# A change to a kernel

A Trainium2 kernel in Tile for eight cores. Each change is traced through the code before it is run; then its result is given, and at the end why.

## The inputs

From the reference program:

~~~python
kernel_name = 'mk_vit_tower_d1_tok_img512_r4_c966cf'
~~~

The reference program's inputs, by name, type and shape, before any split over the cores:

~~~text
x: bfloat16 [64, 3, 224, 224]
L0_tok_W: bfloat16 [128, 2352]
L0_tok_b: bfloat16 [128]
L0_tok_class_token: bfloat16 [1, 128]
L0_tok_pos_embed: bfloat16 [65, 128]
L0_attn_Wq: bfloat16 [128, 128]
L0_attn_bq: bfloat16 [128]
L0_attn_Wk: bfloat16 [128, 128]
L0_attn_bk: bfloat16 [128]
L0_attn_Wv: bfloat16 [128, 128]
L0_attn_bv: bfloat16 [128]
L0_attn_Wo: bfloat16 [128, 128]
L0_attn_bo: bfloat16 [128]
L0_ffn_ln_scale: bfloat16 [128]
L0_ffn_ln_bias: bfloat16 [128]
L0_ffn_shared_in_w: bfloat16 [512, 128]
L0_ffn_shared_out_w: bfloat16 [128, 256]
L0_ffn_shared_out_b: bfloat16 [128]
L0_ffn_expert_in_w: bfloat16 [512, 128]
L0_ffn_expert_out_weight: bfloat16 [8, 128, 256]
L0_ffn_expert_out_bias: bfloat16 [8, 128]
L0_ffn_group_gate_w: bfloat16 [2, 128]
L0_ffn_expert_gate_w: bfloat16 [8, 128]
L0_ffn_group_bias: bfloat16 [2]
L0_ffn_expert_bias: bfloat16 [8]
~~~

## The kernel

This version passes the check below. Lines that stand in the diff are not repeated here, as marked.

~~~python
from concourse import mybir
import concourse.bass as bass
BF = mybir.dt.bfloat16
F32 = mybir.dt.float32
ALU = mybir.AluOpType
ACT = mybir.ActivationFunctionType
AX = mybir.AxisListType
LN_EPS = 1e-5
NI = 4
NW = 2
SEQ = 65
L = NI * SEQ
NP = NI * 64
H = NI // 2
def input_shard_spec():
    return {"x": (("core_a", "core_b", "hbm"), None, None, None)}
def kernel(tc, ins, outs):
    nc = tc.nc
    x = ins["x"]
    out = outs[0]
    V, S, G, T = nc.vector, nc.scalar, nc.gpsimd, nc.tensor
    with tc.sbuf_pool(name="const", bufs=1) as cp, \
            tc.sbuf_pool(name="work", bufs=2) as wp, \
# ... lines 24 to 37 stand in the diff
                with tc.tile_critical(name=f"loadx{w}{hf}", done={(sem, 16 * 3 * H): [xt[w][hf]]}):
                    for j in range(H):
                        for c in range(3):
                            nc.sync.dma_start(
                                out=xt[w][hf][64 * hf + 14 * c:64 * hf + 14 * (c + 1), j, :].rearrange("p (a b) -> p a b", a=8),
                                in_=x[w * NI + hf * H + j, c].rearrange("(a p e) w -> p a (e w)", a=8, e=2)).then_inc(sem, 16)
        ones = cp.tile([128, 128], BF, name="ones")
        V.memset(ones[:], 1.0)
        wz = cp.tile([128, 512], BF, name="wz")
        V.memset(wz[:].bitcast(F32), 0.0)
        vec = cp.tile([32, 128], BF, name="vec")
        V.memset(vec[:], 0.0)
        V.memset(W[:, 2352:3584].bitcast(F32), 0.0)
        V.memset(W[:, 3584 + 2352:].bitcast(F32), 0.0)
        ident = cp.tile([128, 128], BF, name="ident")
        G.memset(ident[:], 0.0)
        G.affine_select(out=ident[:], in_=ident[:], compare_op=ALU.not_equal, fill=1.0, base=0,
                        pattern=[[-1, 128]], channel_multiplier=1)
        wu = ptok.tile([128, 512], F32, name="wu", tag="tok0")
        for k in range(9):
            T.matmul(wu[:], lhsT=ones[:], rhs=wz[:], start=True, stop=True)
        S.preload_act_table_set("natural_log_exp_and_others")
        onem = cp.tile([128, 128], BF, name="onem")
        V.memset(onem[:], 1.0 / 128)
        onem32 = cp.tile([128, 128], F32, name="onem32")
        V.memset(onem32[:], 1.0 / 128)
        cmat = cp.tile([128, 128], BF, name="cmat")
        V.tensor_sub(cmat[:], ident[:], onem[:])
        cmat32 = cp.tile([128, 128], F32, name="cmat32")
        V.tensor_copy(cmat32[:], cmat[:])
        b16 = cp.tile([128, 8, 16], BF, name="b16")
        G.affine_select(out=b16[:], in_=ones[:].rearrange("p (a b) -> p a b", a=8), compare_op=ALU.is_ge, fill=0.0,
                        base=0, pattern=[[-16, 8], [0, 16]], channel_multiplier=1)
        G.affine_select(out=b16[:], in_=b16[:], compare_op=ALU.is_ge, fill=0.0,
                        base=15, pattern=[[16, 8], [0, 16]], channel_multiplier=-1)
        parm = cp.tile([128, 2], F32, name="parm")
        for p in range(2):
            V.reduce_sum(parm[:, p:p + 1], b16[:, p::2, 0], axis=AX.X)
        id64 = cp.tile([128, 64], BF, name="id64")
        V.tensor_add(id64[:], ident[:, 0:64], ident[:, 64:128])
        halfo = cp.tile([128, 2, 65], BF, name="halfo")
        V.memset(halfo[:], 0.0)
        V.memset(halfo[0:64, 0, :], 1.0)
        V.memset(halfo[64:128, 1, :], 1.0)
        oexp = cp.tile([65, 2, 2, 16], BF, name="oexp")
        V.memset(oexp[:], 0.0)
        for p in range(2):
            V.memset(oexp[:, p, p, :], 1.0)
        thr = cp.tile([128, 4, 4], F32, name="thr")
        V.memset(thr[:], -1e-37)
        G.affine_select(out=thr[:], in_=thr[:], compare_op=ALU.is_gt,
                        fill=0.0, base=0, pattern=[[1, 4], [-1, 4]], channel_multiplier=0)
        epsc = cp.tile([128, 3], F32, name="epsc")
        V.memset(epsc[:, 0:1], LN_EPS)
        V.memset(epsc[:, 1:2], LN_EPS * LN_EPS / (1.0 + LN_EPS))
        V.memset(epsc[:, 2:3], 1e-6)
        ones32 = cp.tile([1, 128], F32, name="ones32")
        V.memset(ones32[:], 1.0)
        pe = cp.tile([65, 128], BF, name="pe")
        wqkvo = cp.tile([128, 4, 128], BF, name="wqkvo")
        grow = cp.tile([1, 10], BF, name="grow")
        vec2 = cp.tile([32, 128], BF, name="vec2")
        V.memset(vec2[:], 0.0)
        G.dma_start(out=pe[:], in_=ins["L0_tok_pos_embed"][:, :])
        G.dma_start(out=vec[0:1, :], in_=ins["L0_tok_b"][:].unsqueeze(0))
        G.dma_start(out=vec[1:2, :], in_=ins["L0_tok_class_token"][:, :])
        for r, n in enumerate(["L0_attn_bq", "L0_attn_bk", "L0_attn_bv", "L0_attn_bo"]):
            G.dma_start(out=vec[2 + r:3 + r, :], in_=ins[n][:].unsqueeze(0))
        for r, n in enumerate(["L0_attn_Wq", "L0_attn_Wk", "L0_attn_Wv", "L0_attn_Wo"]):
            G.dma_start(out=wqkvo[:, r, :], in_=ins[n][:, :])
        for r, n in enumerate(["L0_ffn_ln_scale", "L0_ffn_ln_bias"]):
            G.dma_start(out=vec2[r:r + 1, :], in_=ins[n][:].unsqueeze(0))
        G.dma_start(out=vec2[2:4, :], in_=ins["L0_ffn_group_gate_w"][:, :])
        G.dma_start(out=vec2[4:12, :], in_=ins["L0_ffn_expert_gate_w"][:, :])
        G.dma_start(out=grow[:, 0:2], in_=ins["L0_ffn_group_bias"][:].unsqueeze(0))
        G.dma_start(out=grow[:, 2:10], in_=ins["L0_ffn_expert_bias"][:].unsqueeze(0))
        vex = [cp.tile([65, 2, NI, 4, 2, 16], BF, name=f"vex{w}") for w in range(NW)]
        for w in range(NW):
            V.memset(vex[w][:].rearrange("s p i r a d -> s (p i r a d)").bitcast(F32), 0.0)
        win = cp.tile([128, 2, 4, 128], BF, name="win")
        nc.sync.dma_start(out=win[:, 1], in_=ins["L0_ffn_expert_in_w"].rearrange("(a p) c -> p a c", p=128))
        nc.sync.dma_start(out=win[:, 0], in_=ins["L0_ffn_shared_in_w"].rearrange("(a p) c -> p a c", p=128))
        wex = cp.tile([128, 8, 256], BF, name="wex")
        nc.sync.dma_start(out=wex[:], in_=ins["L0_ffn_expert_out_weight"].rearrange("e c k -> c e k"))
        wso = cp.tile([128, 256], BF, name="wso")
        nc.sync.dma_start(out=wso[:], in_=ins["L0_ffn_shared_out_w"][:, :])
        eb = cp.tile([9, 128], BF, name="eb")
        G.dma_start(out=eb[0:8, :], in_=ins["L0_ffn_expert_out_bias"][:, :])
        G.dma_start(out=eb[8:9, :], in_=ins["L0_ffn_shared_out_b"][:].unsqueeze(0))
        hT = [cp.tile([128, NI, SEQ], F32, name=f"hT{w}") for w in range(NW)]
        hb = [cp.tile([128, NI, SEQ], BF, name=f"hb{w}") for w in range(NW)]
        hcb = [cp.tile([128, NI, SEQ], F32, name=f"hcb{w}") for w in range(NW)]
        hc2 = [cp.tile([128, NP + (NI * NW if w == NW - 1 else 0)], F32, name=f"hc2{w}") for w in range(NW)]
        h2 = [cp.tile([128, NP + (NI * NW if w == NW - 1 else 0)], BF, name=f"h2{w}") for w in range(NW)]
        qcm = cp.tile([128, 8], BF, name="qcm")
        cnt = []
        for w in range(NW):
            c_ = cp.tile([128, 3, 9], BF, name=f"cnt{w}")
            V.memset(c_[:, :, 8:9], 1.0)
            cnt.append(c_)
        mine = cp.tile([128, 5, 128], BF, name="mine")
        V.memset(mine[:, 4, :], 0.0)
        every = cp.tile([128, 8, 5, 128], BF, name="every")
        with tc.manual_schedule(engines={mybir.EngineType.PE}):
            V.tensor_copy(W[:, 3584:3584 + 2352], W[:, 0:2352])
# ... lines 143 to 150 stand in the diff
                    S.copy(WT[:, g * 8:(g + 1) * 8, :], pt[:])
                else:
                    V.tensor_copy(WT[:, g * 8:(g + 1) * 8, :], pt[:])
            def tokens(w, chunk):
                tps = [ptok.tile([128, H, 64], F32, name=f"tok{hf}", tag=f"tok{hf}") for hf in range(2)]
                xv = [xt[w][hf][64 * hf:64 * hf + 42].rearrange("p i (a e x j) -> p i a e x j", a=8, e=2, x=8) for hf in range(2)]
                for s in range(56):
                    for hf in range(2):
                        T.matmul(tps[hf][:].rearrange("p i (a x) -> p i a x", a=8), lhsT=WT[64 * hf:64 * hf + 42, s, :],
                                 rhs=xv[hf][:, :, :, s // 28, :, s % 28], start=s == 0, stop=s == 55)
                    if (s + 1) % chunk == 0 and s != 55:
                        yield
                tokens_out(w, tps)
                yield
            def tokens_out(w, tps):
                for dst in (hb[w], hT[w]):
# ... lines 167 to 172 stand in the diff
            T.transpose(pv[:, 0:32], vec[:, :], ident[0:32, 0:32])
            colf = cp.tile([128, 32], F32, name="colf")
            V.tensor_copy(colf[:], pv[:, 0:32])
            pv2 = sml([128, 66], BF, "pv2")
            T.transpose(pv2[:, 0:65], pe[:, :], ident[0:65, 0:65])
            peT = cp.tile([128, 65], BF, name="peT")
            V.tensor_copy(peT[:], pv2[:, 0:65])
            ccol = cp.tile([128, 1], F32, name="ccol")
            V.tensor_mul(ccol[:], colf[:, 1:2], peT[:, 0:1])
            for w in range(NW):
                V.tensor_copy(hb[w][:, :, 0], ccol[:].broadcast_to([128, NI]))
                G.tensor_copy(hT[w][:, :, 0], ccol[:].broadcast_to([128, NI]))
            next(tokA)
            wT = cp.tile([128, 4, 128], BF, name="wT")
            pt = sml([128, 4, 128], BF, "ptq")
            for r in range(4):
                T.transpose(pt[:, r, :], wqkvo[:, r, :], ident[:])
            S.copy(wT[:], pt[:, 0:4, :])
            def prep():
                bvb = cp.tile([128, 2], BF, name="bvb")
                V.tensor_copy(bvb[:, 0:1], colf[:, 4:5])
                pb = sml([128, 16], F32, "pb")
                T.matmul(pb[:, 0:1], lhsT=wT[:, 3, :], rhs=bvb[:, 0:1], start=True, stop=True)
                V.tensor_add(bo2[:], pb[:, 0:1], colf[:, 5:6])
                wm = cp.tile([128, 1], F32, name="wm")
                V.reduce_sum(wm[:], wT[:, 3, :], axis=AX.X)
                V.tensor_scalar_mul(wm[:], wm[:], -1.0 / 128)
                wc = cp.tile([128, 128], F32, name="wc")
                V.tensor_scalar_add(wc[:], wT[:, 3, :], wm[:])
                V.tensor_copy(woc[:, 0, :], wc[:])
                V.tensor_sub(woc[:, 1, :], wc[:], woc[:, 0, :])
                yield
                cb = sml([128, 16], F32, "cb")
                T.matmul(cb[:, 0:1], lhsT=cmat32[:], rhs=bo2[:], start=True, stop=True)
                V.tensor_copy(cbo[:], cb[:, 0:1])
                yield
                pw = sml([128, 32], BF, "pw")
                T.transpose(pw[:], vec2[:, :], ident[0:32, 0:32])
                V.tensor_copy(col2[:], pw[:])
                V.tensor_scalar_mul(ls2[:], col2[:, 0:1], (1.0 + LN_EPS) ** -0.5)
                V.tensor_scalar_mul(gT32[:], col2[:, 2:12], ls2[:])
                pg = sml([1, 10], F32, "pg")
                T.matmul(pg[:], lhsT=col2[:, 1:2], rhs=col2[:, 2:12], start=True, stop=True)
                V.tensor_add(grow32[:], pg[:], grow[:])
                yield
            bo2 = cp.tile([128, 1], F32, name="bo2")
            woc = cp.tile([128, 2, 128], BF, name="woc")
            cbo = cp.tile([128, 1], F32, name="cbo")
            col2 = cp.tile([128, 32], F32, name="col2")
# ... lines 222 to 320 stand in the diff
                                 start=p == 0, stop=p == 1, tile_position=(0, 32 * r), skip_group_check=True)
                for i in range(NI):
                    for p in range(2):
# ... lines 324 to 344 stand in the diff
                                       in1=hT[w][:, :, 0], op0=ALU.add, op1=ALU.add)
            def ffn(w):
                last = w == NW - 1
# ... lines 348 to 354 stand in the diff
                S.activation(rs2[:], va2[:], ACT.Ln, bias=epsc[:, 1:2])
                e_ = S.activation(rs2[:], rs2[:], ACT.Exp, scale=-0.5)
                if last:
                    with tc.issue_after(e_.ins if hasattr(e_, "ins") else e_):
                        S.preload_act_table_set("exp_and_others")
                V.tensor_mul(rs2[:], hc2[w][:], rs2[:])
                fl = wp.tile([128, M], BF, name="fl")
                V.tensor_scalar(fl[:], rs2[:], ls2[:], col2[:, 1:2], op0=ALU.mult, op1=ALU.add)
                tt = [(slice(0, NP, 2), 128), (slice(1, NP, 2), 128)]
# ... lines 364 to 402 stand in the diff
                V.tensor_tensor(ind[:, :, 1], lgs[:, :, 1], lgs[:, :, 0], ALU.is_gt)
                m1 = wp.tile([128, nt, 2], F32, name="m1")
                V.tensor_reduce(m1[:], ev, axis=AX.X, op=ALU.max)
                ex = wp.tile([128, nt, 2, 4], F32, name="ex")
                V.tensor_sub(ex[:], ev, m1[:].unsqueeze(3).broadcast_to([128, nt, 2, 4]))
                S.activation(ex[:], ex[:], ACT.Exp)
                rank = wp.tile([128, nt * 2, 4], F32, name="rank")
                gm = wp.tile([128, nt * 2, 4, 4], F32, name="gm")
                ec = wp.tile([128, nt * 2, 4], F32, name="ec")
                G.tensor_copy(ec[:].rearrange("p (t g) e -> p t g e", g=2), ev)
                ej = ec[:].unsqueeze(2).broadcast_to([128, nt * 2, 4, 4])
                ei = ec[:].unsqueeze(3).broadcast_to([128, nt * 2, 4, 4])
                G.tensor_sub(gm[:], ej, ei)
                V.tensor_tensor(gm[:], gm[:], thr[:].unsqueeze(1).broadcast_to([128, nt * 2, 4, 4]), ALU.is_gt)
                V.tensor_reduce(rank[:], gm[:], axis=AX.X, op=ALU.add)
                cw = cnt[w]
                indb = ind[:].unsqueeze(3).broadcast_to([128, nt, 2, 4])
                rk4 = rank[:].rearrange("p (t g) e -> p t g e", g=2)
# ... lines 421 to 427 stand in the diff
                d = wp.tile([128, nt], F32, name="d")
                V.scalar_tensor_tensor(out=d[:], in0=zd[:, 0], scalar=1e-8, in1=zd[:, 1], op0=ALU.mult, op1=ALU.add)
# ... lines 430 to 463 stand in the diff
                        T.matmul(f[0:m], lhsT=gg[0][:, kc, sl], rhs=soT[:, kc, :], start=False, stop=False)
                    for e in range(8):
                        T.matmul(f[0:m], lhsT=ident[0:m, 0:m], rhs=prs[t][0:m, e, :], start=False, stop=e == 7)
                    dst = mine[0:m, 4, :] if t == 2 else mine[:, 2 * w + t, :]
                    if t % 2:
                        V.tensor_copy(dst, f[0:m])
                    else:
                        S.copy(dst, f[0:m])
                    yield
            winT = cp.tile([128, 8, 128], BF, name="winT")
# ... lines 474 to 481 stand in the diff
                    V.tensor_scalar_mul(winT[:, 4 * u + 2:4 * u + 4], pt[:, 2:4], 0.5)
# ... lines 483 to 516 stand in the diff
            cc.wait_inc(recv, 16, acquire=[every[:]])
        ov = out.rearrange("(r b) s c -> r b s c", r=8)
        for w in range(NW):
            for i in range(NI):
                b = w * NI + i
                (nc.sync if b % 2 else S).dma_start(
                    out=ov[:, b, 1:65, :].rearrange("r (p e) c -> p r (e c)", e=2),
                    in_=every[32 * i:32 * i + 32, :, 2 * w:2 * w + 2, :].rearrange("p r a c -> p r (a c)"))
        nc.sync.dma_start(out=ov[:, :, 0, :].rearrange("r b c -> b r c"), in_=every[0:8, :, 4, :])
~~~

## The check

Each version is built for the chip and then run in the instruction-level simulator with its race detector on. The run must end, and the outputs must be finite and agree with the reference within bounds. A version can fail by a data race, a semaphore race, a deadlock, NaN or inf, wrong values, a read of memory that it has not written, or a refusal by the build. The simulator fills memory that was never written with NaN and refuses most reads of bytes that still belong to an earlier tile. Tile gives a tile its slot at its first write; tiles of one tag take their slots in the order in which the code first writes them, while other ready work may be reordered; a deadlock over slots is found when the kernel is built.

## Change 1, to the kernel above

~~~diff
--- before.py
+++ after.py
@@ -24,14 +24,14 @@
             tc.psum_pool(name="ptok", bufs=1) as ptok, \
             tc.psum_pool(name="pwa", bufs=3) as pwa, \
             tc.psum_pool(name="pwb", bufs=3) as pwb:
-        cur = [0]
-        def sml(shape, dt, name):
-            return (pwa, pwb)[cur[0]].tile(shape, dt, name=name, tag="m")
+        def sml(shape, dt, name, w=0):
+            return (pwa, pwb)[w].tile(shape, dt, name=name, tag="m")
+        def tk(shape, dt, name, k):
+            return ptok.tile(shape, dt, name=name, tag=f"tok{k}")
         W = cp.tile([128, 128 * 56], BF, name="W")
-        lsem = [tc.alloc_semaphore(f"load{k}") for k in range(5)]
-        with tc.tile_critical(name="loadw", done={(lsem[4], 16): [W]}):
-            nc.sync.dma_start(out=W[:, :2352], in_=ins["L0_tok_W"][:, :]).then_inc(lsem[4], 16)
+        nc.sync.dma_start(out=W[:, :2352], in_=ins["L0_tok_W"][:, :])
         xt = [[cp.tile([128, H, 3584], BF, name=f"xt{w}{hf}") for hf in range(2)] for w in range(NW)]
+        lsem = [tc.alloc_semaphore(f"load{k}") for k in range(4)]
         for w in range(NW):
             for hf in range(2):
                 sem = lsem[2 * w + hf]
@@ -143,8 +143,7 @@
             WT = cp.tile([128, 56, 128], BF, name="WT")
             Wv = W[:].rearrange("p (m s) -> p m s", s=56)
             for g in range(7):
-                cur[0] = g % 2
-                pt = sml([128, 8, 128], BF, "pt")
+                pt = sml([128, 8, 128], BF, "pt", g % 2)
                 for u in range(8):
                     T.transpose(pt[:, u, :], Wv[:, :, g * 8 + u], ident[:])
                 if g % 2:
@@ -167,6 +166,7 @@
                     for hf in range(2):
                         V.scalar_tensor_tensor(out=dst[:, hf * H:(hf + 1) * H, 1:65], in0=tps[hf][:], scalar=colf[:, 0:1],
                                                in1=peT[:, 1:65].unsqueeze(1).broadcast_to([128, H, 64]), op0=ALU.add, op1=ALU.mult)
+            npair = NI // 2
             tokA = tokens(0, 28)
             next(tokA)
             pv = sml([128, 96], BF, "pv")
@@ -222,99 +222,106 @@
             ls2 = cp.tile([128, 1], F32, name="ls2")
             gT32 = cp.tile([128, 10], F32, name="gT32")
             grow32 = cp.tile([1, 10], F32, name="grow32")
+            def flat(t):
+                return t[:].rearrange("p i s -> p (i s)")
             def attention(w):
-                last = w == NW - 1
-                hbf = hb[w][:].rearrange("p i s -> p (i s)")
-                hc = sml([128, L], F32, "hc")
+                hbf = flat(hb[w])
+                hc = sml([128, L], F32, "hc", w)
                 T.matmul(hc[:], lhsT=cmat[:], rhs=hbf, start=True, stop=True)
                 yield
                 sq = wp.tile([128, L], BF, name="sq")
                 S.square(sq[:], hc[:])
-                va = sml([128, L], F32, "va")
+                va = sml([128, L], F32, "va", w)
                 T.matmul(va[:], lhsT=onem[:], rhs=sq[:], start=True, stop=True)
                 yield
                 rstd = wp.tile([128, L], F32, name="rstd")
                 S.activation(rstd[:], va[:], ACT.Ln, bias=epsc[:, 0:1])
                 S.activation(rstd[:], rstd[:], ACT.Exp, scale=-0.5)
                 xn = wp.tile([128, NI, SEQ], BF, name="xn")
-                xnf = xn[:].rearrange("p i s -> p (i s)")
+                xnf = flat(xn)
                 V.tensor_mul(xnf, hc[:], rstd[:])
-                kp = sml([128, L], F32, "kp")
+                kp = sml([128, L], F32, "kp", w)
                 T.matmul(kp[:], lhsT=wT[:, 1, :], rhs=xnf, start=True, stop=True)
+                qp = sml([128, L], F32, "qp", w)
+                T.matmul(qp[:], lhsT=wT[:, 0, :], rhs=xnf, start=True, stop=True)
+                yield
                 kr = wp.tile([128, NI, SEQ], BF, name="kr")
-                krf = kr[:].rearrange("p i s -> p (i s)")
+                krf = flat(kr)
                 V.tensor_scalar(krf, kp[:], colf[:, 3:4], 0.0, op0=ALU.add, op1=ALU.max)
-                qp = sml([128, L], F32, "qp")
-                T.matmul(qp[:], lhsT=wT[:, 0, :], rhs=xnf, start=True, stop=True)
-                qr = wp.tile([128, L], BF, name="qr")
-                S.activation(qr[:], qp[:], ACT.Relu, bias=colf[:, 2:3])
-                yield
-                ks = sml([128, L], F32, "ks")
-                T.matmul(ks[:], lhsT=b16[:].rearrange("p a b -> p (a b)"), rhs=krf, start=True, stop=True)
-                vp = sml([65, NI, 4, 2, 16], F32, "vp")
+                qr = wp.tile([128, NI, SEQ], BF, name="qr")
+                S.activation(flat(qr), qp[:], ACT.Relu, bias=colf[:, 2:3])
+                vp = sml([65, NI, 4, 2, 16], F32, "vp", w)
                 for i in range(NI):
                     T.matmul(vp[:, i].rearrange("p r a d -> p (r a d)"), lhsT=xn[:, i, :], rhs=wT[:, 2, :], start=True, stop=True)
-                yield
-                hcp = sml([128, L], F32, "hcp")
-                T.matmul(hcp[:], lhsT=cmat32[:], rhs=hT[w][:].rearrange("p i s -> p (i s)"), start=True, stop=True)
-                V.tensor_scalar_add(hcb[w][:].rearrange("p i s -> p (i s)"), hcp[:], cbo[:])
-                rk = wp.tile([128, L], F32, name="rk")
-                S.activation(rk[:], ks[:], ACT.Ln, bias=epsc[:, 2:3])
-                S.activation(rk[:], rk[:], ACT.Exp, scale=-1.0)
+                ks = sml([128, L], F32, "ks", w)
+                T.matmul(ks[:], lhsT=b16[:].rearrange("p a b -> p (a b)"), rhs=krf, start=True, stop=True)
+                kq = tk([128, npair, 4, 2], F32, "kq", 0)
+                for i in range(NI):
+                    pr, hf = divmod(i, 2)
+                    T.matmul(kq[64 * hf:64 * hf + 64, pr].rearrange("q r a -> q (r a)"), lhsT=kr[:, i, 1:65], rhs=b16[:, :, 0],
+                             start=True, stop=True)
                 kx = wp.tile([128, 2, NI, SEQ], BF, name="kx")
                 for p in range(2):
                     V.tensor_scalar_mul(kx[:, p].rearrange("p i s -> p (i s)"), krf, parm[:, p:p + 1])
-                q = wp.tile([128, NI, SEQ], BF, name="q")
-                qf = q[:].rearrange("p i s -> p (i s)")
-                V.tensor_mul(qf, qr[:], rk[:])
+                rk = wp.tile([128, NI, SEQ], F32, name="rk")
+                S.activation(flat(rk), ks[:], ACT.Ln, bias=epsc[:, 2:3])
+                S.activation(flat(rk), flat(rk), ACT.Exp, scale=-1.0)
+                rkq = wp.tile([128, npair, 4, 2], F32, name="rkq")
+                V.tensor_scalar_add(rkq[:], kq[:], 1e-6)
+                V.reciprocal(rkq[:], rkq[:])
+                for p in range(2):
+                    S.copy(vex[w][:, p, :, :, p, :], vp[:, :, :, p, :])
+                yield
+                ngs = []
+                for r in range(4):
+                    s1 = tk([128, npair, 2, SEQ], F32, "s1", (r + 1) % 2)
+                    for i in range(NI):
+                        pr, hf = divmod(i, 2)
+                        T.matmul(s1[64 * hf:64 * hf + 64, pr], lhsT=qr[32 * r:32 * r + 32, i, 1:65],
+                                 rhs=kx[32 * r:32 * r + 32, :, i, :], start=True, stop=True)
+                    ngr = wp.tile([128, npair, 2], F32, name=f"ngr{r}")
+                    V.tensor_reduce(ngr[:], s1[:], axis=AX.X, op=ALU.max, negate=True)
+                    ngm = wp.tile([128, npair, 2], BF, name=f"ngm{r}")
+                    V.tensor_mul(ngm[:], ngr[:], rkq[:, :, r, :])
+                    ngs.append(ngm)
+                    if r == 1:
+                        yield
+                yield
                 qx = wp.tile([128, NI, 2, 64], BF, name="qx")
                 for p in range(2):
-                    V.tensor_scalar_mul(qx[:, :, p, :], q[:, :, 1:65], parm[:, p:p + 1])
-                for p in range(2):
-                    V.tensor_copy(vex[w][:, p, :, :, p, :], vp[:, :, :, p, :])
+                    V.scalar_tensor_tensor(out=qx[:, :, p, :], in0=qr[:, :, 1:65], scalar=parm[:, p:p + 1], in1=rk[:, :, 1:65],
+                                           op0=ALU.mult, op1=ALU.mult)
                 if w == 0:
-                    V.tensor_mul(qcm[:], b16[:, :, 0], q[:, 0, 0:1].broadcast_to([128, 8]))
-                npair = NI // 2
-                ngs = []
-                for r in range(4):
-                    s1 = sml([128, npair, 2, SEQ], F32, "s1")
-                    for i in range(NI):
-                        pr, hf = divmod(i, 2)
-                        T.matmul(s1[64 * hf:64 * hf + 64, pr], lhsT=q[32 * r:32 * r + 32, i, 1:65],
-                                 rhs=kx[32 * r:32 * r + 32, :, i, :], start=True, stop=True)
-                    ngm = wp.tile([128, npair, 2], BF, name=f"ngm{r}")
-                    V.tensor_reduce(ngm[:], s1[:], axis=AX.X, op=ALU.max, negate=True)
-                    ngs.append(ngm)
-                yield
-                c1 = sml([8, NI, SEQ], F32, "c1")
+                    qc = wp.tile([128, 1], F32, name="qc")
+                    V.tensor_mul(qc[:], qr[:, 0, 0:1], rk[:, 0, 0:1])
+                    V.tensor_mul(qcm[:], b16[:, :, 0], qc[:].broadcast_to([128, 8]))
+                P = wp.tile([65, 4, 2, NI, SEQ], BF, name="P")
+                c1 = sml([8, NI, SEQ], F32, "c1", w)
                 T.matmul(c1[:].rearrange("h i s -> h (i s)"), lhsT=qcm[:], rhs=krf, start=True, stop=True)
                 ngc = wp.tile([8, NI], BF, name="ngc")
                 V.tensor_reduce(ngc[:], c1[:], axis=AX.X, op=ALU.max, negate=True)
-                P = wp.tile([65, 4, 2, NI, SEQ], BF, name="P")
-                sts = []
                 for r in range(4):
-                    st = sml([65, NI, 2, 64], F32, "st")
-                    sts.append(st)
+                    st = sml([65, NI, 2, 64], F32, "st", w)
                     for i in range(NI):
                         T.matmul(st[:, i], lhsT=kr[32 * r:32 * r + 32, i, :], rhs=qx[32 * r:32 * r + 32, i],
                                  start=i == 0, stop=False, skip_group_check=True)
-                yield
-                for r in range(4):
                     for i in range(NI):
                         pr, a = divmod(i, 2)
-                        T.matmul(sts[r][:, 2 * pr:2 * pr + 2, a, :], lhsT=ngs[r][:, pr, a:a + 1].broadcast_to([128, SEQ]),
+                        T.matmul(st[:, 2 * pr:2 * pr + 2, a, :], lhsT=ngs[r][:, pr, a:a + 1].broadcast_to([128, SEQ]),
                                  rhs=ident[:].rearrange("p (h q) -> p h q", h=2), start=False, stop=i == NI - 1,
                                  skip_group_check=True)
-                    S.activation(P[:, r, :, :, 1:65], sts[r][:].rearrange("s i a q -> s a i q"), ACT.Exp)
-                    yield
-                sc = sml([65, NI, 8], F32, "sc")
+                    S.activation(P[:, r, :, :, 1:65], st[:].rearrange("s i a q -> s a i q"), ACT.Exp)
+                    if r == 1:
+                        yield
+                sc = tk([65, NI, 8], F32, "sc", 0)
                 for i in range(NI):
                     T.matmul(sc[:, i, :], lhsT=kr[:, i, :], rhs=qcm[:], start=True, stop=False, skip_group_check=True)
-                    T.matmul(sc[:, i, :], lhsT=ngc[:, i:i + 1].broadcast_to([8, SEQ]), rhs=ident[0:8, 0:8], start=False, stop=True, skip_group_check=True)
+                    T.matmul(sc[:, i, :], lhsT=ngc[:, i:i + 1].broadcast_to([8, SEQ]), rhs=ident[0:8, 0:8], start=False, stop=True,
+                             skip_group_check=True)
                 S.activation(P[:, :, :, :, 0].rearrange("s r a i -> s (r a) i"), sc[:].rearrange("s i h -> s h i"), ACT.Exp)
                 yield
-                den = sml([128, NI, SEQ], F32, "den")
-                av = sml([128, NI, SEQ], F32, "av")
+                den = sml([128, NI, SEQ], F32, "den", w)
+                av = sml([128, NI, SEQ], F32, "av", w)
                 for p in range(2):
                     for r in range(4):
                         T.matmul(den[32 * r:32 * r + 32], lhsT=oexp[:, p].rearrange("s a d -> s (a d)"), rhs=P[:, r, p],
@@ -324,21 +331,27 @@
                         for r in range(4):
                             T.matmul(av[32 * r:32 * r + 32, i, :], lhsT=vex[w][:, p, i, r].rearrange("s a d -> s (a d)"), rhs=P[:, r, p, i, :],
                                      start=p == 0, stop=p == 1, tile_position=(0, 32 * r), skip_group_check=True)
+                hcp = sml([128, L], F32, "hcp", w)
+                T.matmul(hcp[:], lhsT=cmat32[:], rhs=flat(hT[w]), start=True, stop=True)
+                S.activation(flat(hcb[w]), hcp[:], ACT.Identity, bias=cbo[:])
                 yield
                 rd = wp.tile([128, L], F32, name="rd")
-                S.activation(rd[:], den[:].rearrange("p i s -> p (i s)"), ACT.Ln)
+                S.activation(rd[:], flat(den), ACT.Ln)
                 S.activation(rd[:], rd[:], ACT.Exp, scale=-1.0)
                 at = wp.tile([128, NI, SEQ], BF, name="at")
-                atf = at[:].rearrange("p i s -> p (i s)")
-                V.tensor_mul(atf, av[:].rearrange("p i s -> p (i s)"), rd[:])
-                opc = sml([128, NI, SEQ], F32, "opc")
+                V.tensor_mul(flat(at), flat(av), rd[:])
+                opc = sml([128, NI, SEQ], F32, "opc", w)
                 for k in range(2):
-                    T.matmul(opc[:].rearrange("p i s -> p (i s)"), lhsT=woc[:, k, :], rhs=atf, start=k == 0, stop=k == 1)
-                op = sml([128, NI, SEQ], F32, "op")
-                T.matmul(op[:].rearrange("p i s -> p (i s)"), lhsT=wT[:, 3, :], rhs=atf, start=True, stop=True)
-                yield
+                    T.matmul(flat(opc), lhsT=woc[:, k, :], rhs=flat(at), start=k == 0, stop=k == 1)
+                op = sml([128, NI, SEQ], F32, "op", w)
+                T.matmul(flat(op), lhsT=wT[:, 3, :], rhs=flat(at), start=True, stop=True)
+                yield
+                last = w == NW - 1
+                if last:
+                    V.tensor_add(hc2[w][:, NP + w * NI:NP + (w + 1) * NI], opc[:, :, 0], hcb[w][:, :, 0])
                 V.tensor_add(hc2[w][:, 0:NP].rearrange("p (i s) -> p i s", i=NI), opc[:, :, 1:65], hcb[w][:, :, 1:65])
-                V.tensor_add(hc2[NW - 1][:, NP + w * NI:NP + (w + 1) * NI], opc[:, :, 0], hcb[w][:, :, 0])
+                if not last:
+                    V.tensor_add(hc2[NW - 1][:, NP + w * NI:NP + (w + 1) * NI], opc[:, :, 0], hcb[w][:, :, 0])
                 V.scalar_tensor_tensor(out=h2[w][:, 0:NP].rearrange("p (i s) -> p i s", i=NI), in0=op[:, :, 1:65], scalar=bo2[:],
                                        in1=hT[w][:, :, 1:65], op0=ALU.add, op1=ALU.add)
                 V.scalar_tensor_tensor(out=h2[NW - 1][:, NP + w * NI:NP + (w + 1) * NI], in0=op[:, :, 0], scalar=bo2[:],
@@ -348,7 +361,7 @@
                 M = NP + (NI * NW if last else 0)
                 sq2 = wp.tile([128, M], F32, name="sq2")
                 S.square(sq2[:], hc2[w][:])
-                va2 = sml([128, M], F32, "va2")
+                va2 = sml([128, M], F32, "va2", w)
                 T.matmul(va2[:], lhsT=onem32[:], rhs=sq2[:], start=True, stop=True)
                 yield
                 rs2 = wp.tile([128, M], F32, name="rs2")
@@ -364,39 +377,35 @@
                 if last:
                     tt.append((slice(NP, M), NI * NW))
                 nt = len(tt)
-                lg = sml([128, 3, 10], F32, "lg")
+                lg = tk([128, 3, 10], F32, "lg", 0)
                 if last:
                     V.memset(lg[:, 2, :], 0.0)
-                gg = [None, None]
-                def swiglu(u):
-                    g_ = wp.tile([128, 2, M], BF, name=f"g{u}")
-                    for j in range(2):
-                        yield
-                        a = sml([128, M], F32, "a")
-                        T.matmul(a[:], lhsT=winT[:, 4 * u + j, :], rhs=fl[:], start=True, stop=True)
-                        b = sml([128, M], F32, "b")
-                        T.matmul(b[:], lhsT=winT[:, 4 * u + 2 + j, :], rhs=fl[:], start=True, stop=True)
-                        th = wp.tile([128, M], F32, name="th")
-                        sg = wp.tile([128, M], BF, name="sg")
-                        ab = wp.tile([128, M], BF, name="ab")
-                        if last:
-                            S.activation(sg[:], a[:], ACT.Tanh, scale=0.5)
-                            V.scalar_tensor_tensor(out=ab[:], in0=sg[:], scalar=1.0, in1=a[:], op0=ALU.add, op1=ALU.mult)
-                        else:
-                            S.activation(th[:], a[:], ACT.Exp, scale=-1.0)
-                            V.tensor_scalar(th[:], th[:], 1.0, 1e18, op0=ALU.add, op1=ALU.min)
-                            S.activation(th[:], th[:], ACT.Ln, scale=0.5)
-                            S.activation(sg[:], th[:], ACT.Exp, scale=-1.0)
-                            V.tensor_mul(ab[:], sg[:], a[:])
-                        V.tensor_mul(g_[:, j], ab[:], b[:])
-                    gg[u] = g_
+                gg = [wp.tile([128, 2, M], BF, name=f"g{u}") for u in range(2)]
+                def swiglu(u, j):
+                    a = sml([128, M], F32, "a", w)
+                    T.matmul(a[:], lhsT=winT[:, 4 * u + j, :], rhs=fl[:], start=True, stop=True)
+                    b = sml([128, M], F32, "b", w)
+                    T.matmul(b[:], lhsT=winT[:, 4 * u + 2 + j, :], rhs=fl[:], start=True, stop=True)
+                    th = wp.tile([128, M], F32, name="th")
+                    sg = wp.tile([128, M], BF, name="sg")
+                    ab = wp.tile([128, M], BF, name="ab")
+                    if last:
+                        S.activation(sg[:], a[:], ACT.Tanh, scale=0.5)
+                        V.scalar_tensor_tensor(out=ab[:], in0=sg[:], scalar=1.0, in1=a[:], op0=ALU.add, op1=ALU.mult)
+                    else:
+                        S.activation(th[:], a[:], ACT.Exp, scale=-1.0)
+                        V.tensor_scalar(th[:], th[:], 1.0, 1e18, op0=ALU.add, op1=ALU.min)
+                        S.activation(th[:], th[:], ACT.Ln, scale=0.5)
+                        S.activation(sg[:], th[:], ACT.Exp, scale=-1.0)
+                        V.tensor_mul(ab[:], sg[:], a[:])
+                    V.tensor_mul(gg[u][:, j], ab[:], b[:])
                 for t, (sl, m) in enumerate(tt):
                     T.matmul(lg[0:m, t, :], lhsT=rs2[:, sl], rhs=gT32[:], start=True, stop=False, skip_group_check=True)
                     T.matmul(lg[0:m, t, :], lhsT=ones32[0:1, 0:m], rhs=grow32[:], start=False, stop=True, skip_group_check=True)
-                yield from swiglu(1)
-                yield
                 lgs = wp.tile([128, nt, 10], F32, name="lgs")
                 V.tensor_copy(lgs[:], lg[:, 0:nt, :])
+                swiglu(1, 0)
+                yield
                 ev = lgs[:, :, 2:10].rearrange("p t (g e) -> p t g e", g=2)
                 ind = wp.tile([128, nt, 2], F32, name="ind")
                 V.tensor_tensor(ind[:, :, 0], lgs[:, :, 0], lgs[:, :, 1], ALU.is_ge)
@@ -421,7 +430,7 @@
                 cwv = cw[:, 0:nt, 0:8].rearrange("p t (g e) -> p t g e", g=2)
                 V.scalar_tensor_tensor(out=cwv, in0=rk4, scalar=2.0, in1=indb, op0=ALU.is_lt, op1=ALU.mult)
                 wz2 = wp.tile([128, 2, nt, 2, 4], F32, name="wz2")
-                V.tensor_mul(wz2[:, 0], ex[:], indb)
+                G.tensor_mul(wz2[:, 0], ex[:], indb)
                 V.tensor_mul(wz2[:, 1], ex[:], cwv)
                 zd = wp.tile([128, 2, nt], F32, name="zd")
                 V.tensor_reduce(zd[:].rearrange("p k t -> p (k t)"), wz2[:].rearrange("p k t g e -> p (k t) (g e)"), axis=AX.X, op=ALU.add)
@@ -430,34 +439,37 @@
                 V.reciprocal(d[:], d[:])
                 comb = wp.tile([128, nt, 8], F32, name="comb")
                 V.tensor_mul(comb[:], wz2[:, 1].rearrange("p t g e -> p t (g e)"), d[:].unsqueeze(2).broadcast_to([128, nt, 8]))
+                swiglu(1, 1)
                 yield
                 cT = wp.tile([9, 3, 128], BF, name="cT")
-                pc = sml([9, 3, 128], BF, "pc")
+                pc = tk([9, 3, 128], BF, "pc", 1)
                 for t, (sl, m) in enumerate(tt):
                     T.transpose(pc[:, t, 0:m], cw[0:m, t, :], ident[0:m, 0:m])
                 V.tensor_copy(cT[:, 0:2, :], pc[:, 0:2, :])
                 if last:
                     V.tensor_copy(cT[:, 2, 0:NI * NW], pc[:, 2, 0:NI * NW])
+                swiglu(0, 0)
+                yield
                 prs = []
                 for t, (sl, m) in enumerate(tt):
-                    ys = []
+                    pr_ = wp.tile([128, 8, 128], BF, name=f"pr{t}")
                     for e4 in range(2):
-                        y = sml([128, 4, 128], F32, "y")
-                        ys.append(y)
+                        y = tk([128, 4, 128], F32, "y", e4)
                         for kc in range(2):
                             T.matmul(y[0:m], lhsT=gg[1][:, kc, sl], rhs=exT[:, kc, 4 * e4:4 * e4 + 4, :],
                                      start=kc == 0, stop=kc == 1)
-                    pr_ = wp.tile([128, 8, 128], BF, name=f"pr{t}")
-                    V.tensor_mul(pr_[0:m, 0:4], ys[0][0:m], comb[0:m, t, 0:4].unsqueeze(2).broadcast_to([m, 4, 128]))
-                    V.tensor_mul(pr_[0:m, 4], ys[1][0:m, 0], comb[0:m, t, 4:5].broadcast_to([m, 128]))
-                    for e in range(5, 8):
-                        S.mul(pr_[0:m, e, :], ys[1][0:m, e - 4, :], comb[0:m, t, e:e + 1])
+                        if e4 == 0:
+                            V.tensor_mul(pr_[0:m, 0:4], y[0:m], comb[0:m, t, 0:4].unsqueeze(2).broadcast_to([m, 4, 128]))
+                        else:
+                            V.tensor_mul(pr_[0:m, 4], y[0:m, 0], comb[0:m, t, 4:5].broadcast_to([m, 128]))
+                            for e in range(5, 8):
+                                S.mul(pr_[0:m, e, :], y[0:m, e - 4, :], comb[0:m, t, e:e + 1])
                     prs.append(pr_)
+                    if t == 0:
+                        swiglu(0, 1)
                     yield
-                    if t == 0:
-                        yield from swiglu(0)
                 for t, (sl, m) in enumerate(tt):
-                    f = ptok.tile([128, 128], F32, name="f", tag=f"tok{t % 2}")
+                    f = sml([128, 128], F32, "f", w)
                     T.matmul(f[0:m], lhsT=h2[w][:, sl], rhs=ident[:], start=True, stop=False)
                     T.matmul(f[0:m], lhsT=cT[:, t, 0:m], rhs=eb[:], start=False, stop=False)
                     for kc in range(2):
@@ -474,8 +486,8 @@
             soT = cp.tile([128, 2, 128], BF, name="soT")
             exT = cp.tile([128, 2, 8, 128], BF, name="exT")
             def ffn_weights():
-                for u in range(2):
-                    pt = sml([128, 4, 128], BF, "pt")
+                for u in (1, 0):
+                    pt = tk([128, 4, 128], BF, "pt", u)
                     for r in range(4):
                         T.transpose(pt[:, r, :], win[:, u, r, :], ident[:])
                     S.copy(winT[:, 4 * u:4 * u + 2], pt[:, 0:2])
@@ -483,34 +495,35 @@
                     yield
                 for kc in range(2):
                     for e4 in range(2):
-                        pt = sml([128, 4, 128], BF, "pt")
+                        pt = tk([128, 4, 128], BF, "pt", e4)
                         for e in range(4):
                             T.transpose(pt[:, e, :], wex[:, 4 * e4 + e, kc * 128:(kc + 1) * 128], ident[:])
                         (V.tensor_copy if e4 else S.copy)(exT[:, kc, 4 * e4:4 * e4 + 4], pt[:])
                         yield
-                pt = sml([128, 2, 128], BF, "pt")
+                pt = tk([128, 2, 128], BF, "pt", 0)
                 for r in range(2):
                     T.transpose(pt[:, r, :], wso[:, r * 128:(r + 1) * 128], ident[:])
                 S.copy(soT[:], pt[:])
                 yield
-            cur[0] = 0
-            for _ in prep():
+            def chain(*gs):
+                for g_ in gs:
+                    yield from g_
+            wa = chain(attention(0), ffn(0))
+            wb = chain(attention(1), ffn(1))
+            fb = chain(tokens(1, 14))
+            for _ in range(3):
+                next(wa)
+                next(fb)
+            for _ in fb:
                 pass
-        for w in range(NW):
-            cur[0] = w
-            for _ in attention(w):
-                pass
-            if w == 0:
-                cur[0] = 1
-                for _ in tokens(1, 56):
-                    pass
-        cur[0] = 0
-        for _ in ffn_weights():
-            pass
-        for w in range(NW):
-            cur[0] = w
-            for _ in ffn(w):
-                pass
+            fill = chain(prep(), ffn_weights())
+            DONE = object()
+            for _ in range(40):
+                ea = next(wa, DONE)
+                eb_ = next(wb, DONE)
+                ec_ = next(fill, DONE)
+                if ea is DONE and eb_ is DONE and ec_ is DONE:
+                    break
         with tc.collective(replica_groups=[list(range(8))], shared_outs=[every[:]], sems=1) as cc:
             (recv,) = cc.sems
             cc.remote_dma_broadcast_einops(every[:], mine[:], remote_sem=recv, repeat="R p a f -> S p R a f")
~~~

### Trace

1. The hunks in order:
   - Top: `cur[0]` becomes an argument `w=0` of `sml` (pools pwa/pwb, tag "m", 3 slots each). `tk` is new (ptok, tags tok0/tok1, 1 slot each). The load of `W` leaves its critical section, and `lsem` drops from 5 to 4.
   - `pt` takes `g % 2`; `npair` is hoisted.
   - `attention`: adds `kq`, `rkq`, `ngr`, `qc`; `s1` now uses `qr`; `q` is gone; `st` is finished one r at a time; `hcp` moves behind `av`; `s1`, `sc`, `kq` go to tok tags.
   - `ffn`: `va2` takes `w`; `lg`, `pc`, `y` go to tok tags; `swiglu(u, j)` is a plain function; one multiply moves to G; `f` goes to pwa/pwb.
   - `ffn_weights`: order u=1,0, on tok tags.
   - Driver: three generators `wa`, `wb`, `fill` interleave inside the `manual_schedule` block for PE.

2. Is the load of `W` still ordered? `nc.sync.dma_start(out=W[:, :2352], ...)` is now an ordinary tracked write, and `V.tensor_copy(W[:, 3584:3584 + 2352], W[:, 0:2352])` is a tracked read of it, so the semaphore is generated. The x loads index `lsem[2 * w + hf]`, at most 3, with 4 allocated. Each has its own semaphore. Closed.

3. Driver trips. Before the loop, `wa` makes three steps: `hc`; `va`; `kp` and `qp`. `fb` stops after s = 13, 27, 41 and then runs to its end. `tps` hold tok0/tok1 meanwhile, and those three steps of `wa` use only pwa. With A, B, F the steps of `wa`, `wb`, `fill`, trip 1 is A4, B1, F1; trip n is A(n+3), Bn, Fn. Attention has 10 yields, so A11 (trip 8) is its tail plus `va2`. A12 to A18 end near trip 15, and B, with three token groups, ends near trip 21. The 40 trips suffice.

4. Is each value from `fill` produced in the code before its reader?
   - `bo2`, `woc`: F1. `woc` is read in A10 (trip 7) and `bo2` in A11 (trip 8).
   - `cbo`: F2; read by `S.activation(flat(hcb[w]), hcp[:], ACT.Identity, bias=cbo[:])` in A9, trip 6.
   - `col2`, `ls2`, `gT32`, `grow32`: F3; read in A12, trip 9.
   - `winT` for u=1: F4, read at trip 9; for u=0: F5, read in A14, trip 11.
   - `exT`: F6 to F9; read in A15, trip 12.
   - `soT`: F10; read by `f` in A17, trip 14.
   - `qcm`: written in A7 (trip 4); B first reads it in B7 (trip 7).
   B trails A by three trips, so its reads are later still.

5. Can PE order and slots form a cycle? PE now runs in code order, so a tile whose release needs a matmul behind the one that waits for its slot would hang.
   - pwa in A3/A4: `hc`, `va`, `kp`, `qp`, `vp`, `ks`. `qp` needs `hc` or `va` back; `V.tensor_mul(xnf, hc[:], rstd[:])` frees both before `kp` can even run. `ks` needs `kp` read by `krf`, which is also its operand.
   - A9/A10: `den`, `av`, `hcp` fill three slots; `opc` needs one back, and its operand `at` reads `den` and `av`. `hcp` is read by ScalarE with `cbo` ready.
   - A10/A11: `opc`, `op`, then `va2`. Between A10 and A11 `fill` is already on tok tags. `va2` needs `hc2`, which reads `opc`, and one slot was free anyway.
   - F1 to F3 put `pb`, `cb`, `pw`, `pg` in pwa; each has one VectorE reader needing no later matmul.
   - `st`: four were open at once in code order before; now each is read by its Exp before the next but two is needed.
   No cycle appears here.

6. tok tags with one slot each. tok0 in code order: `tps[0]`, A `kq` (trip 1), A `s1` r=1 (2), r=3 (3), B `kq` (4), then in trip 5 A `sc`, B `s1` r=1, F5, and so on to A `y` then B `lg` in trip 12. Does any stay open across a yield? `kq` is read by `V.tensor_scalar_add(rkq[:], kq[:], 1e-6)`, `s1` by the reduce, `sc` by Exp, `lg` by the `lgs` copy, which now stands before `swiglu(1, 0)`, `y` by products with `comb` from an earlier step. All readers stand in the same step. tok1 (`s1` r=0,2, `pc`, `y`, `pt`) behaves alike.

7. Shared SBUF tags in `wp`, two slots. Tags such as `xn`, `P`, `g0`, `ngm0` have one tile per w, so two in total. `th`, `sg`, `ab` repeat, but each is consumed within its call. `gg` tiles get all columns from j=0 and j=1 before use: u=1 by A13, u=0 by A15 after t=0, with `f` in A17.

8. Arithmetic of `kq`. `b16[p, a]` is 1 where p lies in head a, so `kq[64*hf+q, pr, h]` sums `kr` of position q+1 over head h = 2r+a. `ks` is the same sum spread over channels. `ngr` is minus the maximum of the unscaled product, and multiplying by positive `rkq[:, :, r, :]` gives minus the scaled maximum. Shapes are [128, 2, 2] on both sides. This shift is added to every key of one query and cancels in `den`, so a small difference between the reciprocal and the Ln/Exp route does not reach the output. `qx` = `qr` × parity × `rk`, formerly the same product rounded once.

9. PSUM bits. Each `kq` matmul is a complete group; a later `start=True` clears bits but keeps data, as the Trainium skill's PSUM page states. `kq` covers 2 × 2 × 64 partitions, so no unwritten element is read. In `st`, i=0 clears the 2 KiB bank, i=1..3 overwrite, and the four shift matmuls add over (pr, a) = 4 combinations. Only one group set is open in that bank.

10. Different row tiles in one bank? The K=32 matmuls of `st` are now directly followed by K=128 ones in the same bank. The skill's collision finding is for different row tiles of one tiling mode; a K=128 matmul occupies every row group, including r's, so it cannot run beside the K=32 one on that group. `s1` of r=0 and r=2 share tok1, but the reduce stands between them.

11. Engine rules. `G.tensor_mul(wz2[:, 0], ex[:], indb)` touches only SBUF. The `S.copy` of `vp` and the `Identity` read PSUM, allowed for ScalarE. VectorE takes at most one PSUM input in each changed line. For the last group, `V.memset(lg[:, 2, :], 0.0)` still precedes the matmuls.

12. Table set: B12 preloads "exp_and_others" in trip 12, while A's last Ln sits in A15 of that trip, earlier in code. If ScalarE work were reordered, the skill's ScalarE page says a load is placed before any activation that needs one; that costs time only.

13. Outside the hunks, the lines of `ffn` use the changed names unaltered (`gg`, `prs`). The riskiest new access is the shared single-slot tok0 under PE code order; the same-step readers of step 6 close it. The forecast is that the version passes.

Verdict before the run: it passes the check (chance of passing: 83 in 100).

### Result

The version passed the check.

## Why change 1 passed

A near version deadlocked:

~~~text
concourse.bass_interp.DeadlockException: Deadlock detected!
Tile kq_597 (needed by I-598, InstMatmult from kernel.py::261) is waiting for a slot of tag 'tok0' of pool 'ptok' (bufs=1); all of that tag's slots are held by tok0_487.
If the tiles on a line above must be live at the same time, raise bufs= for their tag or give some of them another tag.
Core 0, ins I-599, InstMatmult from kernel.py::261 deadlocked waiting for instruction I-598, InstMatmult from kernel.py::261 to start in instruction I-599
Core 0, ins I-600, InstMatmult from kernel.py::261 deadlocked waiting for instruction I-598, InstMatmult from kernel.py::261 to start in instruction I-600
[cut]
~~~

From that version to this one:

~~~diff
--- before.py
+++ after.py
@@ -512,7 +512,9 @@
             wb = chain(attention(1), ffn(1))
             fb = chain(tokens(1, 14))
-            for _ in range(4):
+            for _ in range(3):
                 next(wa)
-                next(fb, None)
+                next(fb)
+            for _ in fb:
+                pass
             fill = chain(prep(), ffn_weights())
             DONE = object()
~~~

The easiest place to break is tag tok0 of `ptok` (bufs=1), shared by the token accumulators and the new `kq = tk([128, npair, 4, 2], F32, "kq", 0)`. `tokens(1, 14)` first writes its `tok0` tile in its first step and reads it in `tokens_out`, after s = 55. The generator yields after s = 13, 27 and 41; only its fourth step finishes. `kq` is first written in the fourth step of `wa`. Here `for _ in range(3)` stops `wa` after `kp` and `qp`, and `for _ in fb:` runs the last 14 of the 56 positions and `tokens_out` before the main loop takes that fourth step.

The near version looped four times with `next(wa)` before `next(fb, None)`. Its fourth `next(wa)` emitted `kq` while s = 42 to 55 were still to come. The message says the same: `kq_597` waits for tok0, held by `tok0_487`. Under `manual_schedule` for PE, those matmuls stand behind I-598, as I-599 and I-600 do in the message, so the slot could not come free.

The deciding rule comes from the code and the message: with one slot, every instruction on an engine kept in code order that a tile's release needs must precede the next tile's first write on that engine. That manual scheduling keeps PE in code order is read from its name and the message.

The trace in hindsight. Step 3 decided it: `fb` "then runs to its end" while `wa` uses "only pwa". Step 6, "All readers stand in the same step", is false for `tps[0]`, which it lists: that tile is written over four generator steps and read in the fourth. Step 13 therefore credits "the same-step readers" wrongly; for the token tiles the drain closes it. Step 5 puts `hc` and `va` under "A3/A4"; they are in A1 and A2. Step 9, "`kq` covers 2 × 2 × 64 partitions", is wrong: 2 × 64 = 128 partitions, and the pair index is in the free dimension. Step 10's claim that the K=32 and K=128 matmuls cannot overlap is inference; the simulator pass does not settle it for the chip. The pass settles the slot doubts of steps 5 to 7, at the build.

To carry over. When generators are interleaved under a manual PE order, find each single-slot PSUM tile held across a yield and check that its last accumulating matmuls and its readers are emitted before another generator first writes that tag.
